# A change to a kernel

A Trainium2 kernel in raw Bass. Each change is traced through the code before it is run; then its result is given, and at the end why.

## The kernel

This version passes the check below. Parts that the changes do not touch are left out, as marked.

~~~python
from contextlib import ExitStack
import concourse.bass as bass
from concourse import mybir
P = 128
ALU = mybir.AluOpType
ACT = mybir.ActivationFunctionType
F32 = mybir.dt.float32
BF16 = mybir.dt.bfloat16
F16 = mybir.dt.float16
I32 = mybir.dt.int32
AX = mybir.AxisListType.X
RMAX = bass.bass_isa.ReduceOp.max
# ... lines 13 to 17 left out
GB = 4
SLOTS = 16
BPW = 3
TILES = 5
def gnn_program(nc, x, adj, weight, bias, node_w, edge_w, W1, out):
    N, D = x.shape
    NB = N // P
    NG = NB // GB
    KD = D // P
    DY = D + 1
# ... lines 28 to 34 stand in the diff
    UW = N // UNITS
    GT = GB * TILES
    EW = TILES * P
    MASK = -(1 << 23)
    TPC = CH // P
    table_h = nc.dram_tensor("table_h", [N, D], F32, kind="Internal").ap()
    table_y = nc.dram_tensor("table_y", [N, DYP], F32, kind="Internal").ap()
    rows = lambda t: t.rearrange("(b p) d -> p b d", p=P)
    x_r, out_r, th_r, ty_r = rows(x), rows(out), rows(table_h), rows(table_y)
    with ExitStack() as ctx:
        def sb(name, shape, dt=F32):
            return ctx.enter_context(nc.sbuf_tensor(name, shape, dt))
        def sem(name):
            return ctx.enter_context(nc.semaphore(name))
        bank = [ctx.enter_context(nc.psum_tensor(f"bank{i}", [P, CH], F32)) for i in range(8)]
        ident = sb("ident", [P, P])
        rhs_g = sb("rhs_g", [P, KD, DY])
        w0 = sb("w0", [P, KD, D])
        w1 = sb("w1", [P, KD, D])
        bias_bc = sb("bias_bc", [P, D])
        eps_t = sb("eps_t", [P, 1])
# ... lines 56 to 58 left out
        x1 = gx[:, :, 0:D]
        logit = sb("logit", [P, NB])
        natt = sb("natt", [P, NB])
        alpha = sb("alpha", [P, NB])
# ... lines 63 to 74 left out
        work = sb("work", [P, WORK])
        def arena(off, *shape, dt=F32):
            n = 1
            for s in shape:
                n *= s
            words = n if dt == F32 else (n + 1) // 2
            v = work[:, off:off + words]
            if dt != F32:
                v = v.bitcast(dt)
            if len(shape) == 2:
                v = v.rearrange("p (a b) -> p a b", a=shape[0])
            if len(shape) == 3:
                v = v.rearrange("p (a b c) -> p a b c", a=shape[0], b=shape[1])
            return v, off + words
        bar = sem("bar")
        bars = {}
        def barrier(eng):
            n = bars.get(eng, 0) + 1
            bars[eng] = n
            eng.drain().then_inc(bar, 1)
            eng.wait_ge(bar, 5 * n)
        def skewed(eng, a, b, b_first=False):
# ... lines 97 to 113 left out
        grp = lambda g: bass.ds(g * GB, GB) if not isinstance(g, int) else slice(g * GB, g * GB + GB)
# ... lines 115 to 205 left out
        def ga_sp(e):
            e.dma_start(hn, th_r).then_inc(A["hn"], 16)
            with e.Fori(0, NB) as i:
                e.wait_ge(A["done"], i + 1)
                e.dma_start(ad, adj[bass.ds(i * P, P), :]).then_inc(A["adj"], 16)
                e.dma_start(xr, x[bass.ds(i * P, P), :]).then_inc(A["x"], 16)
            e.wait_ge(A["done"], NB + 1)
        def ga_dve(d):
            d.sem_inc(A["done"], 1)
            d.sem_inc(A["masked"], 2)
# ... lines 216 to 220 left out
            with d.Fori(0, NB) as i:
                d.wait_ge(A["adj"], 16 * (i + 1))
                d.tensor_scalar(em, ad, 0.0, NEG_BIG, ALU.is_le, ALU.mult)
                d.drain()
                for c in range(NCH):
                    d.wait_ge(A["scores"], NCH * i + c + 1)
                    d.tensor_tensor(em[:, c * CH:(c + 1) * CH], em[:, c * CH:(c + 1) * CH],
                                    bank[c % 2][:, :], ALU.add).then_inc(A["masked"], 1)
# ... lines 229 to 235 left out
                d.drain().then_inc(A["weights"], 1)
# ... lines 237 to 242 left out
                d.wait_ge(A["proj"], i + 1)
                d.scalar_tensor_tensor(x1[:, bass.ds(i, 1), :], bank[7][:, 0:D], sc[:, 4:5], xr, ALU.mult, ALU.add)
                d.drain().then_inc(A["done"], 1)
        def ga_pe(t):
            t.sem_inc(A["stage_free"], 1)
            with t.Fori(0, NB) as i:
# ... lines 249 to 253 left out
                t.sem_inc(A["setT"], 1)
            t.wait_ge(A["setTc"], NB + 1)
            with t.Fori(0, NB) as i:
# ... lines 257 to 262 left out
                for c in range(NCH):
# ... lines 264 to 267 left out
                    last.then_inc(A["scores"], 1)
                t.wait_ge(A["weights"], i + 1)
# ... lines 270 to 284 left out
                add_chunk(NCH - 1).then_inc(A["agg"], 1)
                t.wait_ge(A["aggc"], i + 1)
# ... lines 287 to 292 left out
                last.then_inc(A["proj"], 1)
        def ga_act(a):
            a.sem_inc(A["setTc"], 1)
# ... lines 296 to 300 left out
            with a.Fori(0, NB) as i:
                a.wait_ge(A["gT"], i + 1)
                a.activation(gT.rearrange("p a b -> p (a b)"), bank[2][:, 0:D], ACT.Copy).then_inc(A["gTc"], 1)
                a.wait_ge(A["max"], i + 1)
                a.activation(em, em, ACT.Exp, bias=sc[:, 1:2], accum_out=sc[:, 2:3]).then_inc(A["exp"], 1)
                for c in range(NCH):
                    a.wait_ge(A["pt"], NCH * i + c + 1)
                    a.activation(pt[:, c % 2, :], bank[3 + c % 2][:, :], ACT.Copy).then_inc(A["ptc"], 1)
                a.wait_ge(A["agg"], i + 1)
                a.activation(ag, bank[5][:, 0:D], ACT.Copy).then_inc(A["aggc"], 1)
                a.wait_ge(A["aggT"], i + 1)
                a.activation(agT.rearrange("p a b -> p (a b)"), bank[6][:, 0:D], ACT.Copy).then_inc(A["aggTc"], 1)
        adu, o = arena(0, 2, UNITS, UW)
# ... lines 314 to 322 stand in the diff
        posc, o = arena(o, TILES)
        t16, o = arena(o, 2, GB, SLOTS)
        ia, o = arena(o, GB, SLOTS)
        ib, o = arena(o, GB, SLOTS)
        wf, o = arena(o, GB, SLOTS)
        cf, o = arena(o, GB, SLOTS)
        tp, o = arena(o, GB, SLOTS)
        r1, o = arena(o, GB, SLOTS)
        e48, o = arena(o, GB, BPW * SLOTS)
        s16, o = arena(o, GB, SLOTS)
        nv, o = arena(o, 2, GB)
        nvb, o = arena(o, GB, dt=BF16)
        cnt, o = arena(o, 2, GB, UNITS)
        ends, o = arena(o, 2, GB)
        vt, o = arena(o, GB, 2 * SLOTS + 2, dt=F16)
        oh, o = arena(o, 2 * GT, SLOTS)
        oh = oh.rearrange("p (k n) s -> p k n s", k=2)
        rr, o = arena(o, GT)
        jt, o = arena(o, GT, SLOTS)
# ... lines 342 to 364 stand in the diff
        last_e = sb("last_e", [P, NB])
        bad = sb("bad", [P, NB])
        badc = sb("badc", [P, 2])
        pdum = sb("pdum", [P, 1])
        flag = sb("flag", [P, 1], I32)
        t6b = bank[6][:, :].bitcast(BF16)
        L = {n: sem("fa_" + n) for n in (
            "conv",
            "pack",
            "key",
            "nv",
            "start",
            "m",
            "v",
            "idx",
            "x",
            "xb",
            "ott",
            "otc",
            "exp_g",
            "dot",
# ... lines 386 to 394 stand in the diff
            "proj",
            "x1",
            "flag1")}
        L["adj"] = [[sem(f"fa_adj{n}{h}") for h in range(UNITS)] for n in range(2)]
        L["gat"] = [[sem(f"fa_gat{k}{b}") for b in range(GB)] for k in range(2)]
# ... lines 400 to 425 stand in the diff
                    for h in range(UNITS):
                        e.wait_ge(L["conv"], 2 * UNITS * j + UNITS * n + h + 1)
                        e.dma_start(adu[:, n, h, :], adj[bass.ds((2 * j + 2 + n) * P, P), h * UW:(h + 1) * UW]) \
# ... lines 429 to 470 stand in the diff
                    p.drain()
                    for n in range(GT):
# ... lines 473 to 478 stand in the diff
                    p.drain().then_inc(L["xb"], 1)
            staged(p, body)
        ix = ixf.bitcast(I32)
        def fast_flag(p):
            p.wait_ge(L["flag1"], 1)
            p.partition_all_reduce(badc[:, 1:2], badc[:, 0:1], P, RMAX)
            p.drain()
            p.tensor_copy(flag[:, :], badc[:, 1:2])
            p.drain()
        def general_if(eng, general=None, fast=None):
            f = eng.value_load(flag[0:1, 0:1], min_val=0, max_val=1)
            with eng.If(f > 0):
                if general:
                    general(eng)
                eng.nop()
            with eng.Else():
                if fast:
                    fast(eng)
                eng.nop()
        def fast_pe(t):
# ... lines 499 to 505 stand in the diff
                        t.wait_ge(L["otc"], GB * g + b + 1)
# ... lines 507 to 514 stand in the diff
                            for c in range(3):
                                last = t.matmul(bank[4 + n % 2][:, 0:D], am[:, k, b, q * P:(q + 1) * P],
# ... lines 517 to 613 stand in the diff
                then(d, d.tensor_scalar(ti, ti, KEY - 1, None, ALU.bitwise_and))
                d.tensor_copy(wf, tw)
                then(d, d.tensor_copy(cf, ti))
                then(d, d.tensor_scalar(tp.bitcast(I32), wf.bitcast(I32), MASK, None, ALU.bitwise_and))
                for v in range(BPW):
                    if v + 1 < BPW:
                        d.tensor_tensor(r1, (wf, r1)[v > 0], tp, ALU.subtract)
                    then(d, d.scalar_tensor_tensor(e48[:, :, v * SLOTS:(v + 1) * SLOTS], tp, float(KEY), cf,
                                                   ALU.mult, ALU.add))
# ... lines 623 to 627 left out
                for b in range(GB):
                    d.match_replace(e48[:, b, :], s16[:, b, 0:8], e48[:, b, :], -1.0)
                d.drain()
                for b in range(GB):
                    d.max(s16[:, b, 8:16], e48[:, b, :])
                d.drain()
                d.tensor_scalar(wf, s16, float(KEY), None, ALU.is_ge)
                then(d, d.tensor_copy(ti, s16))
                d.tensor_reduce(nv[:, k, :], wf, AX, ALU.add)
# ... lines 637 to 660 stand in the diff
                    d.wait_ge(L["v"], 2 * g + v + 1)
# ... lines 662 to 668 stand in the diff
                                        bc(rr, [P, GT, SLOTS], 2), ALU.is_equal))
                then(d, d.tensor_tensor(jt, jt, oh[:, k, :, :], ALU.mult))
                then(d, d.tensor_reduce(jj, jt, AX, ALU.add))
                then(d, d.tensor_scalar(jj, jj, float(127 * KEY + N - 1), float(127 * KEY), ALU.min, ALU.subtract))
                then(d, d.tensor_scalar(ix[:, k, :], jj, 0.0, None, ALU.max))
# ... lines 674 to 679 stand in the diff
                    n = b * TILES + q
                    d.wait_ge(L["exp_g"], GT * g + n + 1)
# ... lines 682 to 757 stand in the diff
        s_mx = sem("s_mx")
        s_sq = sem("s_sq")
        s_ys = sem("s_ys")
        s_gm = sem("s_gm")
        s_ysz = sem("s_ysz")
        s_tyo = [sem("s_tyo0"), sem("s_tyo1")]
        s_cc = sem("s_cc")
        s_cd = sem("s_cd")
# ... lines 766 to 777 left out
        def then(d, ins):
            d.drain()
# ... lines 780 to 826 left out
        M = {n: sem("gm_" + n) for n in ("y", "adj", "adj_used", "t", "tc", "nom", "nomc", "alpha")}
        def gm_sp(e):
            e.dma_start(yr, ty_r).then_inc(M["y"], 16)
            with e.Fori(0, NB) as i:
                e.wait_ge(M["t"], NCH * (i + 1))
                e.wait_ge(M["alpha"], i + 1)
                e.dma_start(ad2, adj[bass.ds(i * P, P), :]).then_inc(M["adj"], 16)
        def gm_pe(t):
            t.sem_inc(M["t"], NCH)
            t.wait_ge(M["y"], 16)
            with t.Fori(0, NB) as i:
                t.wait_ge(M["adj"], 16 * (i + 1))
# ... lines 839 to 855 left out
        def gm_act(a):
            a.sem_inc(M["nomc"], 1)
            with a.Fori(0, NB) as i:
                for c in range(NCH):
                    a.wait_ge(M["t"], NCH * (i + 1) + c + 1)
                    a.activation(at2[:, c % 2, :], bank[3 + c % 2][:, :], ACT.Copy).then_inc(M["tc"], 1)
# ... lines 862 to 865 left out
        def gm_dve(d):
            d.sem_inc(M["alpha"], 1)
            with d.Fori(0, NB) as i:
                d.wait_ge(M["adj"], 16 * (i + 1))
                d.tensor_reduce(alpha[:, bass.ds(i, 1)], ad2, AX, ALU.add).then_inc(M["alpha"], 1)
# ... lines 871 to 891 left out
        F["gat"] = [[sem(f"fm_gat{k}{b}") for b in range(GB)] for k in range(2)]
        def fm_pool(p):
# ... lines 894 to 896 left out
            with p.Fori(0, NG // 2) as j:
                for k in (0, 1):
                    g = 2 * j + k
                    p.wait_ge(F["idx"], g + 1)
# ... lines 901 to 903 left out
                    for n in range(GT):
                        p.indirect_dma_start(gt2[:, k, n, :], None, table_y,
                                             bass.IndirectOffsetOnAxis(ix2[:, k, n:n + 1], 0)) \
                            .then_inc(F["gat"][k][n // TILES], 16)
        def fm_dve(d):
            d.sem_inc(F["m"], 2)
            d.wait_ge(F["const"], 1)
            with d.Fori(0, NG // 2) as j:
                for k in (0, 1):
# ... lines 913 to 917 left out
                    d.drain().then_inc(F["idx"], 1)
# ... lines 919 to 923 left out
        def fm_pe(t):
            t.sem_inc(F["t"], 2)
            t.sem_inc(F["nom"], 2 * GB)
            t.wait_ge(F["const"], 1)
            with t.Fori(0, NG // 2) as j:
                for k in (0, 1):
                    g = 2 * j + k
                    for b in range(GB):
# ... lines 932 to 938 left out
                        t.wait_ge(F["gat"][k][b], 8 * TILES * (g - k) + 16 * TILES)
# ... lines 940 to 944 left out
        def fm_act(a):
            a.sem_inc(F["tc"], 2)
            a.sem_inc(F["nomc"], 2)
            with a.Fori(0, NG // 2) as j:
                for k in (0, 1):
                    g = 2 * j + k
                    for b in range(GB):
                        a.wait_ge(F["t"], GB * g + b + 3)
                        a.wait_ge(F["nom"], GB * g + 2 * GB + b - 1)
                        a.activation(otf[:, b % 2, :, :],
                                     bank[6 + b % 2][:, :].bitcast(BF16)[:, 0:EW].rearrange("p (q n) -> p q n", q=TILES),
                                     ACT.Copy).then_inc(F["tc"], 1)
                        a.wait_ge(F["nom"], GB * g + 2 * GB + b + 1)
                        a.activation(nom[:, at(g * GB + b), :], bank[4 + b % 2][:, 0:DY], ACT.Copy)
                        a.activation(fs[:, b % 2, :], bank[4 + b % 2][:, 0:D], ACT.Square,
                                     accum_out=S0[:, at(g * GB + b)])
                        a.drain().then_inc(F["nomc"], 1)
        S0, DN, RD, S4, WW, NN, TA, SS1, FF, S5, F3, U1, U2, U3, U4 = (cs(k) for k in range(15))
        den = nom[:, :, D]
# ... lines 964 to 1015 left out
        def _(e):
            e.dma_start(ew, edge_w.rearrange("(c p) d -> p c d", p=P)).then_inc(s_w, 16)
            e.dma_start(nw, node_w.rearrange("(c p) d -> p (c d)", p=P), allow_slow_non_contiguous=True).then_inc(s_w, 16)
            e.dma_start(w0[:, :, :], weight.rearrange("(c p) d -> p c d", p=P)).then_inc(s_w, 16)
            e.dma_start(w1[:, :, :], W1.rearrange("(c p) d -> p c d", p=P)).then_inc(s_w, 16)
            e.dma_start(bias_bc[:, :], bias.rearrange("(a d) -> a d", a=1).broadcast_to([P, D])).then_inc(s_w, 16)
            def load(g, k):
                e.wait_ge(f0.x_used, g + 1)
                e.dma_start(xs[:, k, :, :], x_r[:, grp(g), :]).then_inc(f0.x_in[k], 16)
            def store(g, k):
                e.wait_ge(f0.h, GB * (g + 1))
                e.dma_start(th_r[:, grp(g), :], hs[:, k, :, :]).then_inc(s_th, 16)
                e.wait_ge(s_th, 16 * (g + 1))
                e.sem_inc(s_stored, 1)
            e.sem_inc(s_stored, 2)
            for n in range(2):
                for h in range(UNITS):
                    e.dma_start(adu[:, n, h, :], adj[n * P:(n + 1) * P, h * UW:(h + 1) * UW]).then_inc(L["adj"][n][h], 16)
# ... lines 1034 to 1040 left out
            def store_y(g, k):
                e.wait_ge(s_ys, g + 1)
                e.dma_start(ty_r[:, grp(g), :], ys[:, k, :, :]).then_inc(s_tyo[k], 16)
            for g in range(NG):
                store_y(g, g % 2)
            for k in (0, 1):
                e.wait_ge(s_tyo[k], 16 * NG // 2)
# ... lines 1048 to 1050 left out
            for g in range(NG):
                e.wait_ge(s_o, GB * (g + 1))
                e.dma_start(out_r[:, grp(g), :], x1[:, grp(g), :]).then_inc(s_out, 16)
            e.wait_ge(s_out, 16 * NG)
        @block.gpsimd
        def _(p):
# ... lines 1057 to 1072 left out
            p.sem_inc(s_restfree, 2)
# ... lines 1074 to 1094 left out
        def _(a):
            a.sem_inc(f0.x_used, 2)
# ... lines 1097 to 1108 left out
            def hi(g, k):
                for b in range(GB):
                    a.wait_ge(f0.prod, GB * (g + 2) + b + 1)
                    a.activation(gx_b[:, at(g * GB + b), 0:D], bank[2 + b][:, 0:D], ACT.Copy).then_inc(s_hi, 1)
# ... lines 1113 to 1127 left out
            def mx_out(g, k):
# ... lines 1129 to 1133 left out
                a.sem_inc(f1.prod_used, 1)
            a.sem_inc(f1.prod_used, 1)
# ... lines 1136 to 1160 left out
        def _(t):
            for f in (f0, f1):
                t.sem_inc(f.t, 2 * GB)
                t.sem_inc(f.prod, 2 * GB)
# ... lines 1165 to 1191 left out
        def _(d):
# ... lines 1193 to 1200 left out
            for f in (f0, f1):
                d.sem_inc(f.hT, 1)
            d.sem_inc(f0.prod_used, 1)
# ... lines 1204 to 1207 left out
            def rest(g, k):
                d.wait_ge(s_restfree, g + 1)
                for b in range(GB):
                    d.wait_ge(s_hi, GB * g + b + 1)
                    d.tensor_tensor(res[:, k, b, :], bank[2 + b][:, 0:D], gx_b[:, at(g * GB + b), 0:D],
                                    ALU.subtract).then_inc(s_rest, 1)
# ... lines 1214 to 1264 left out
~~~

## The check

Each version is built for the chip and then run in the instruction-level simulator with its race detector on. The run must end, and the outputs must be finite and agree with the reference within bounds. A version can fail by a data race, a semaphore race, a deadlock, NaN or inf, wrong values, a read of memory that it has not written, or a refusal by the build. The simulator fills memory that was never written with NaN and refuses most reads of bytes that still belong to an earlier tile.

## Change 1, to the kernel above

~~~diff
--- before.py
+++ after.py
@@ -28,7 +28,7 @@
     DYP = DY + 3
     CH = 512
     NCH = N // CH
-    WORK = 29800
+    WORK = 30500
     KEY = 256
     BITS = N // KEY
     UNITS = 2
@@ -314,9 +314,9 @@
         abf, o = arena(o, UNITS, UW, dt=BF16)
         gat, o = arena(o, 2 * GT, D)
         gat = gat.rearrange("p (k n) d -> p k n d", k=2)
-        key, o = arena(o, 2, KEY)
         wid, o = arena(o, BITS, P, dt=BF16)
-        idb = wid[:, 0, :]
+        idb, o = arena(o, P, dt=BF16)
+        iokb, o = arena(o, KEY, dt=BF16)
         upper, o = arena(o, P, dt=BF16)
         iow, o = arena(o, EW, dt=F16)
         iok, o = arena(o, KEY)
@@ -342,23 +342,23 @@
         jj, o = arena(o, GT)
         ixf, o = arena(o, 2, GT)
         ee, o = arena(o, 2, GT)
-        e3, o = arena(o, GT, 4, dt=BF16)
-        ohe, o = arena(o, GT * 3, SLOTS, dt=BF16)
-        ohe = ohe.rearrange("p (n q) s -> p n q s", q=3)
         es, o = arena(o, GB, SLOTS)
         sm, o = arena(o, 6, GB)
-        pr, o = arena(o, 2, GB, SLOTS)
-        p3, o = arena(o, GB * 3, SLOTS, dt=BF16)
-        p3 = p3.rearrange("p (b q) s -> p b q s", q=3)
+        pr, o = arena(o, GB, SLOTS)
+        m3, o = arena(o, GB, 4, dt=BF16)
         pe_, o = arena(o, GT)
-        aT, o = arena(o, 2, KD, P)
-        ot, o = arena(o, GT, P, dt=BF16)
-        am1, o = arena(o, EW, dt=BF16)
+        ot, o = arena(o, GT, P)
+        otp, o = arena(o, GT, P)
+        am1, o = arena(o, 2, EW, dt=BF16)
+        print("arena", o)
         assert o <= WORK, o
         xr2 = xs
         flat = front[:, :, :].rearrange("p a n -> p (a n)")
         am = flat[:, 2 * GB * D:2 * GB * D + GB * EW].bitcast(BF16).rearrange("p (k b e) -> p k b e", k=2, b=GB)
-        otp = flat[:, 2 * GB * D + GB * EW:2 * GB * D + GB * EW + 2 * EW].rearrange("p (k q n) -> p k q n", k=2, q=TILES)
+        spare = flat[:, 2 * GB * D + GB * EW:]
+        key = spare[:, 0:2 * KEY].rearrange("p (a b) -> p a b", a=2)
+        aT = spare[:, 2 * KEY:2 * KEY + 2 * D].rearrange("p (k c n) -> p k c n", k=2, c=KD)
+        oe = spare[:, 2 * KEY + 2 * D:2 * KEY + 2 * D + GT * SLOTS].rearrange("p (n s) -> p n s", s=SLOTS)
         junk = fs[:, :, :]
         idx = sb("idx", [P, NB * TILES], I32)
         first_e = sb("first_e", [P, NB])
@@ -386,9 +386,11 @@
             "ohe",
             "es",
             "smax",
+            "m3",
             "pexp",
-            "p3",
-            "pb",
+            "mx",
+            "den",
+            "less",
             "otp",
             "agg",
             "aggc",
@@ -400,26 +402,32 @@
         def fast_constants(p):
             p.iota(iow, pattern=[[1, EW]], base=0, channel_multiplier=0, allow_small_or_imprecise_dtypes=True)
             p.iota(iok, pattern=[[1, KEY]], base=0, channel_multiplier=0, allow_small_or_imprecise_dtypes=True)
+            p.drain()
             p.iota(posc, pattern=[[P, TILES]], base=0, channel_multiplier=1, allow_small_or_imprecise_dtypes=True)
             p.memset(wid, 0.0)
+            p.tensor_copy(idb, ident[:, :])
+            p.tensor_copy(iokb, iok)
             p.memset(upper, 1.0)
             p.memset(bad[:, :], 0.0)
             p.drain()
             for m in range(BITS):
-                p.affine_select(out=wid[:, m, :], in_=wid[:, m, :], compare_op=ALU.not_equal, fill=float(1 << m),
+                p.affine_select(out=wid[:, m, :], in_=wid[:, m, :], compare_op=ALU.not_equal, fill=float(KEY << m),
                                 base=0, pattern=[[-1, P]], channel_multiplier=1)
             p.affine_select(out=upper, in_=upper, compare_op=ALU.is_gt, fill=0.0, base=0, pattern=[[1, P]],
                             channel_multiplier=-1)
             p.drain()
         def staged(eng, body):
-            body((0, 0), None, None)
-            body((1, 1), (0, 0), None)
-            with eng.Fori(0, (NG - 2) // 2) as j:
+            def step(n):
+                stage = lambda d: (n - d, (n - d) % 2) if 0 <= n - d < NG else None
+                body(stage(0), stage(1), stage(2), stage(3))
+            for n in range(3):
+                step(n)
+            with eng.Fori(0, (NG - 3) // 2) as j:
                 for k in (0, 1):
                     g = 2 * j + k
-                    body((g + 2, k), (g + 1, 1 - k), (g, k))
-            body(None, (NG - 1, 1), (NG - 2, 0))
-            body(None, None, (NG - 1, 1))
+                    body((g + 3, 1 - k), (g + 2, k), (g + 1, 1 - k), (g, k))
+            for n in range(3 + (NG - 3) // 2 * 2, NG + 3):
+                step(n)
         def fast_load(e):
             with e.Fori(0, (NB - 2) // 2) as j:
                 for n in range(2):
@@ -429,42 +437,49 @@
                             .then_inc(L["adj"][n][h], 16)
         def fast_act(a):
             a.sem_inc(L["otc"], 1)
-            a.sem_inc(L["aggc"], GB)
-            def body(wd, ls, at_):
-                for b in range(GB):
+            def body(wd, ls, at_, ag_):
+                def conv(u):
                     if wd:
                         g, k = wd
-                        if b == 0 and not isinstance(g, int):
-                            a.wait_ge(L["nv"], g - 1)
-                        for h in range(UNITS):
-                            a.wait_ge(L["adj"][b % 2][h], 16 * (2 * g + b // 2 + 1))
-                            a.wait_ge(L["pack"], UNITS * GB * g + UNITS * b + h + 1)
-                            a.activation(abf[:, h, :], adu[:, b % 2, h, :], ACT.Copy,
-                                         accum_out=cnt[:, k, b, h:h + 1]).then_inc(L["conv"], 1)
+                        b, h = u // UNITS, u % UNITS
+                        a.wait_ge(L["adj"][b % 2][h], 16 * (2 * g + b // 2 + 1))
+                        a.wait_ge(L["pack"], UNITS * GB * g + UNITS * b + h + 1)
+                        a.activation(abf[:, h, :], adu[:, b % 2, h, :], ACT.Copy,
+                                     accum_out=cnt[:, k, b, h:h + 1]).then_inc(L["conv"], 1)
+                if wd and not (isinstance(wd[0], int) and wd[0] < 2):
+                    a.wait_ge(L["nv"], wd[0] - 1)
+                for b in range(GB):
                     if at_:
                         g, k = at_
                         if b == 0:
-                            a.wait_ge(L["otp"], GB * g + GB)
+                            a.wait_ge(L["otp"], g + 1)
                         a.wait_ge(L["ott"], GB * g + b + 1)
                         a.activation(ot[:, b * TILES:(b + 1) * TILES, :],
                                      t6b[:, 0:EW].rearrange("p (q n) -> p q n", q=TILES),
                                      ACT.Copy).then_inc(L["otc"], 1)
+                    if ag_:
+                        g, k = ag_
+                        a.wait_ge(L["agg"], GB * g + b + 2 * GB + 1)
+                        a.wait_ge(L["proj"], GB * g + b + 1)
+                        a.activation(aT[:, b % 2, :, :].rearrange("p c n -> p (c n)"), bank[4 + b % 2][:, 0:D],
+                                     ACT.Copy).then_inc(L["aggc"], 1)
+                    conv(b)
+                for u in range(GB, UNITS * GB):
+                    conv(u)
                 if at_:
                     g, k = at_
                     a.wait_ge(L["smax"], g + 1)
-                    a.activation(pr[:, 0, :, :], es, ACT.Exp).then_inc(L["pexp"], 1)
                     for b in range(GB):
-                        a.wait_ge(L["agg"], GB * g + b + 9)
-                        a.wait_ge(L["proj"], GB * g + b + 1)
-                        a.activation(aT[:, b % 2, :, :].rearrange("p c n -> p (c n)"), bank[4 + b % 2][:, 0:D],
-                                     ACT.Copy).then_inc(L["aggc"], 1)
+                        a.activation(pr[:, b, :], es[:, b, :], ACT.Exp, bias=sm[:, 1, b:b + 1],
+                                     accum_out=sm[:, 2, b:b + 1])
+                    a.drain().then_inc(L["den"], 1)
+                    a.wait_ge(L["less"], g + 1)
+                    a.activation(pe_, ee[:, 1, :], ACT.Exp).then_inc(L["pexp"], 1)
             staged(a, body)
         def fast_pool(p):
-            def body(wd, ls, at_):
+            def body(wd, ls, at_, ag_):
                 if ls:
                     g, k = ls
-                    p.wait_ge(L["x1"], GB * g + GB)
-                    p.dma_start(xr2[:, k, :, :], x_r[:, grp(g), :]).then_inc(L["x"], 16)
                     p.wait_ge(L["agg"], GB * g + GB)
                     p.wait_ge(L["idx"], g + 1)
                     p.tensor_tensor(pdum[:, :], eps_t[:, :], eps_t[:, :], ALU.add)
@@ -473,6 +488,8 @@
                         p.indirect_dma_start(gat[:, k, n, :], None, table_h,
                                              bass.IndirectOffsetOnAxis(ix[:, k, n:n + 1], 0)) \
                             .then_inc(L["gat"][k][n // TILES], 16)
+                    p.wait_ge(L["x1"], GB * g + GB)
+                    p.dma_start(xr2[:, k, :, :], x_r[:, grp(g), :]).then_inc(L["x"], 16)
                     p.wait_ge(L["x"], 16 * (g + 1))
                     for b in range(GB):
                         p.tensor_tensor(xr2[:, k, b, :], xr2[:, k, b, :], bias_bc[:, :], ALU.add)
@@ -499,7 +516,28 @@
             t.sem_inc(L["pack"], UNITS)
             t.sem_inc(L["agg"], 2 * GB)
             t.sem_inc(L["proj"], 2)
-            def body(wd, ls, at_):
+            def body(wd, ls, at_, ag_):
+                def pack(u):
+                    if wd:
+                        g, k = wd
+                        b, h = u // UNITS, u % UNITS
+                        if h == 0:
+                            t.wait_ge(L["key"], GB * g + b + 1)
+                            t.matmul(bank[b % 2][:, 0:KEY], idb, iokb, start=True, stop=False)
+                        t.wait_ge(L["conv"], UNITS * GB * g + UNITS * b + h + 1)
+                        for m in range(BITS // UNITS):
+                            mm = h * BITS // UNITS + m
+                            last = t.matmul(bank[b % 2][:, 0:KEY], wid[:, mm, :], abf[:, h, m * KEY:(m + 1) * KEY],
+                                            start=False, stop=(mm == BITS - 1))
+                        last.then_inc(L["pack"], 1)
+                def proj(b):
+                    g, k = ag_
+                    t.wait_ge(L["aggc"], GB * g + b + 1)
+                    t.wait_ge(L["x1"], GB * g + 2 * GB + b)
+                    for c in range(KD):
+                        last = t.matmul(bank[7][:, 0:D], aT[:, b % 2, c, :], w0[:, c, :],
+                                        start=(c == 0), stop=(c == KD - 1))
+                    last.then_inc(L["proj"], 1)
                 for b in range(GB):
                     if at_:
                         g, k = at_
@@ -507,8 +545,41 @@
                         for q in range(TILES):
                             last = t.transpose(t6b[:, q * P:(q + 1) * P], am[:, k, b, q * P:(q + 1) * P], idb)
                         last.then_inc(L["ott"], 1)
-                        if b == 0:
-                            t.wait_ge(L["aggc"], GB * g + GB)
+                    if ag_:
+                        g, k = ag_
+                        t.wait_ge(L["otp"], g + 2)
+                        if b >= 2:
+                            t.wait_ge(L["aggc"], GB * g + b - 1)
+                        for c in range(KD):
+                            for q in range(TILES):
+                                n = b * TILES + q
+                                last = t.matmul(bank[4 + b % 2][:, c * P:(c + 1) * P],
+                                                gat[:, k, n, c * P:(c + 1) * P], otp[:, n, :],
+                                                start=(q == 0), stop=(q == TILES - 1))
+                        last.then_inc(L["agg"], 1)
+                        if b:
+                            proj(b - 1)
+                    pack(b)
+                    if ls and b == 1:
+                        t.wait_ge(L["nv"], ls[0] + 1)
+                        t.matmul(bank[2][:, 0:GB], upper, nvb, start=True, stop=True).then_inc(L["start"], 1)
+                if ag_:
+                    proj(GB - 1)
+                if ls:
+                    g, k = ls
+                    for b in range(GB):
+                        t.wait_ge(L["m"], GB * g + b + 1)
+                        for q in range(TILES):
+                            last = t.matmul(bank[2 + b // 2][:, ((b % 2) * TILES + q) * 33:
+                                                             ((b % 2) * TILES + q) * 33 + 33],
+                                            am[:, k, b, q * P:(q + 1) * P], vt[:, b, 0:33], start=True, stop=True)
+                        if b % 2:
+                            last.then_inc(L["v"], 1)
+                if at_ and ag_:
+                    t.wait_ge(L["aggc"], GB * ag_[0] + GB)
+                for b in range(GB):
+                    if at_:
+                        g, k = at_
                         for q in range(TILES):
                             n = b * TILES + q
                             t.wait_ge(L["dot"], GT * g + n + 1)
@@ -517,97 +588,46 @@
                                                 gx_b[:, at(g * GB + b), c * D:(c + 1) * D],
                                                 start=(c == 0), stop=(c == 2))
                             last.then_inc(L["exp_g"], 1)
-                    if wd:
-                        g, k = wd
-                        t.wait_ge(L["key"], GB * g + b + 1)
+                    if b in (1, 2):
                         for h in range(UNITS):
-                            t.wait_ge(L["conv"], UNITS * GB * g + UNITS * b + h + 1)
-                            for m in range(BITS // UNITS):
-                                mm = h * BITS // UNITS + m
-                                last = t.matmul(bank[b % 2][:, 0:KEY], wid[:, mm, :],
-                                                abf[:, h, m * KEY:(m + 1) * KEY],
-                                                start=(mm == 0), stop=(mm == BITS - 1))
-                            last.then_inc(L["pack"], 1)
-                if ls:
-                    g, k = ls
-                    t.wait_ge(L["nv"], g + 1)
-                    t.wait_ge(L["x1"], GB * g + GB)
-                    t.matmul(bank[7][:, 0:GB], upper, nvb, start=True, stop=True).then_inc(L["start"], 1)
-                    for b in range(GB):
-                        t.wait_ge(L["m"], GB * g + b + 1)
-                        for q in range(TILES):
-                            last = t.matmul(bank[2 + b // 2][:, ((b % 2) * TILES + q) * 33:
-                                                             ((b % 2) * TILES + q) * 33 + 33],
-                                            am[:, k, b, q * P:(q + 1) * P], vt[:, b, 0:33], start=True, stop=True)
-                        if b % 2:
-                            last.then_inc(L["v"], 1)
+                            pack(GB + (b - 1) * UNITS + h)
                 if at_:
                     g, k = at_
                     t.wait_ge(L["ohe"], g + 1)
                     t.wait_ge(L["otc"], GB * g + GB + 1)
-                    t.wait_ge(L["x1"], GB * g + 2 * GB)
                     for b in range(GB):
                         for q in range(TILES):
                             n = b * TILES + q
-                            last = t.matmul(bank[7][:, b * 48:b * 48 + 48], ot[:, n, :],
-                                            ohe[:, n, :, :].rearrange("p q s -> p (q s)"),
+                            last = t.matmul(bank[2][:, b * SLOTS:(b + 1) * SLOTS], ot[:, n, :], oe[:, n, :],
                                             start=(q == 0), stop=(q == TILES - 1))
                     last.then_inc(L["es"], 1)
-                    t.wait_ge(L["p3"], g + 1)
-                    if ls:
-                        t.wait_ge(L["idx"], g + 2)
-                    for b in range(GB):
-                        for q in range(TILES):
-                            n = (b % 2) * TILES + q
-                            last = t.matmul(bank[2 + b // 2][:, n * 48:n * 48 + 48], am[:, k, b, q * P:(q + 1) * P],
-                                            p3[:, b, :, :].rearrange("p q s -> p (q s)"), start=True, stop=True)
-                        if b % 2:
-                            last.then_inc(L["pb"], 1)
-                    def proj(b):
-                        t.wait_ge(L["aggc"], GB * g + GB + b + 1)
-                        t.wait_ge(L["x1"], GB * g + 2 * GB + b)
-                        for c in range(KD):
-                            last = t.matmul(bank[7][:, 0:D], aT[:, b % 2, c, :], w0[:, c, :],
-                                            start=(c == 0), stop=(c == KD - 1))
-                        last.then_inc(L["proj"], 1)
-                    for b in range(GB):
-                        t.wait_ge(L["gat"][k][b], 8 * TILES * (g - k) + 16 * TILES)
-                        t.wait_ge(L["otp"], GB * g + GB + b + 1)
-                        if b >= 2:
-                            t.wait_ge(L["aggc"], GB * g + b + 3)
-                        for c in range(KD):
-                            for q in range(TILES):
-                                last = t.matmul(bank[4 + b % 2][:, c * P:(c + 1) * P],
-                                                gat[:, k, b * TILES + q, c * P:(c + 1) * P], otp[:, b % 2, q, :],
-                                                start=(q == 0), stop=(q == TILES - 1))
-                        last.then_inc(L["agg"], 1)
-                        if b:
-                            proj(b - 1)
-                    proj(GB - 1)
+                    t.wait_ge(L["m3"], g + 1)
+                    for n in range(GT):
+                        last = t.matmul(bank[3][:, n * 4:n * 4 + 3], am[:, k, n // TILES, n % TILES * P:
+                                                                        (n % TILES + 1) * P],
+                                        m3[:, n // TILES, 0:3], start=True, stop=True)
+                    last.then_inc(L["mx"], 1)
             staged(t, body)
         def fast_dve(d):
             d.sem_inc(L["key"], 2)
             d.sem_inc(L["dot"], 2)
-            d.sem_inc(L["otp"], GB)
+            d.sem_inc(L["otp"], 1)
             d.sem_inc(L["x1"], 2 * GB)
             bc = lambda v, shape, axis: v.unsqueeze(axis).broadcast_to(shape)
             def keys(g, k, pair):
                 bs = (2 * pair, 2 * pair + 1)
                 for b in bs:
                     d.wait_ge(L["pack"], UNITS * GB * g + UNITS * (b + 1) + UNITS)
-                    d.scalar_tensor_tensor(key[:, b % 2, :], bank[b % 2][:, 0:KEY], float(KEY), iok, ALU.mult,
-                                           ALU.add).then_inc(L["key"], 1)
+                    d.max(t16[:, k, b, 0:8], bank[b % 2][:, 0:KEY])
                 d.drain()
                 for b in bs:
-                    d.max(t16[:, k, b, 0:8], key[:, b % 2, :])
-                d.drain()
-                for b in bs:
-                    d.match_replace(key[:, b % 2, :], t16[:, k, b, 0:8], key[:, b % 2, :], -1.0)
+                    d.match_replace(key[:, b % 2, :], t16[:, k, b, 0:8], bank[b % 2][:, 0:KEY], -1.0) \
+                        .then_inc(L["key"], 1)
                 d.drain()
                 for b in bs:
                     d.max(t16[:, k, b, 8:16], key[:, b % 2, :])
                 d.drain()
-            def edge_list(g, k):
+            def edge_list(g, k, ag_):
                 ti, tw = ia.bitcast(I32), ib.bitcast(I32)
                 then(d, d.tensor_copy(ti, t16[:, k, :, :]))
                 then(d, d.tensor_scalar(tw, ti, 8, None, ALU.logical_shift_right))
@@ -637,24 +657,34 @@
                 then(d, d.tensor_scalar(tw, ti, 8, None, ALU.logical_shift_right))
                 d.tensor_copy(nvb, nv[:, k, :])
                 d.tensor_reduce(alpha[:, grp(g)], cnt[:, k, :, :], AX, ALU.add)
+                d.tensor_copy(tp, tw)
                 d.drain().then_inc(L["nv"], 1)
-                then(d, d.tensor_scalar(ti, ti, KEY - 1, None, ALU.bitwise_and))
-                then(d, d.tensor_copy(tp, tw))
+                d.tensor_scalar(ti, ti, KEY - 1, None, ALU.bitwise_and)
+                d.tensor_tensor(sm[:, 5, :], alpha[:, grp(g)], nv[:, k, :], ALU.not_equal)
+                then(d, d.tensor_scalar(tw, tp.bitcast(I32), 23, None, ALU.logical_shift_right))
                 d.tensor_copy(vt[:, :, SLOTS:2 * SLOTS], ti)
-                then(d, d.tensor_scalar(tw, tp.bitcast(I32), 23, None, ALU.logical_shift_right))
                 d.tensor_copy(vt[:, :, 0:SLOTS], tw)
-                d.tensor_tensor(sm[:, 5, :], alpha[:, grp(g)], nv[:, k, :], ALU.not_equal)
+                if ag_:
+                    new_x(*ag_, 0)
                 d.wait_ge(L["start"], g + 1)
-                then(d, d.tensor_copy(ends[:, 0, :], bank[7][:, 0:GB]))
+                then(d, d.tensor_copy(ends[:, 0, :], bank[2][:, 0:GB]))
                 d.tensor_copy(vt[:, :, 2 * SLOTS:2 * SLOTS + 1].rearrange("p b o -> p (b o)"), ends[:, 0, :])
+                d.tensor_copy(first_e[:, grp(g)], ends[:, 0, :])
                 then(d, d.tensor_tensor(ends[:, 1, :], ends[:, 0, :], nv[:, k, :], ALU.add))
-                d.tensor_copy(first_e[:, grp(g)], ends[:, 0, :])
                 d.tensor_copy(last_e[:, grp(g)], ends[:, 1, :])
                 d.scalar_tensor_tensor(bad[:, grp(g)], ends[:, 1, :], float(EW), sm[:, 5, :], ALU.is_gt, ALU.max)
-                for b in range(GB):
-                    then(d, d.tensor_scalar(am1, iow, ends[:, 1, b:b + 1], None, ALU.is_lt))
-                    d.scalar_tensor_tensor(am[:, k, b, :], iow, ends[:, 0, b:b + 1], am1, ALU.is_ge, ALU.mult)
+                d.tensor_scalar(am1[:, 0, :], iow, ends[:, 1, 0:1], None, ALU.is_lt)
+                for b in range(GB):
+                    if b + 1 < GB:
+                        d.tensor_scalar(am1[:, 1 - b % 2, :], iow, ends[:, 1, b + 1:b + 2], None, ALU.is_lt)
+                    if b == 0:
+                        d.drain()
+                    d.scalar_tensor_tensor(am[:, k, b, :], iow, ends[:, 0, b:b + 1], am1[:, b % 2, :],
+                                           ALU.is_ge, ALU.mult)
                     d.drain().then_inc(L["m"], 1)
+                if ag_:
+                    new_x(*ag_, 1)
+                    new_x(*ag_, 2)
                 for v in range(2):
                     half = slice(v * GT // 2, (v + 1) * GT // 2)
                     sel = bank[2 + v][:, 0:33 * GT // 2].rearrange("p (n s) -> p n s", s=33)
@@ -662,7 +692,10 @@
                     d.tensor_tensor(rr[:, half].rearrange("p (b q) -> p b q", q=TILES), bc(posc, [P, 2, TILES], 1),
                                     sel[:, :, 32].rearrange("p (b q) -> p b q", q=TILES), ALU.subtract)
                     d.tensor_copy(jt[:, half, :], sel[:, :, SLOTS:2 * SLOTS])
-                    d.drain()
+                d.drain()
+                for v in range(2):
+                    half = slice(v * GT // 2, (v + 1) * GT // 2)
+                    sel = bank[2 + v][:, 0:33 * GT // 2].rearrange("p (n s) -> p n s", s=33)
                     d.scalar_tensor_tensor(jt[:, half, :], sel[:, :, 0:SLOTS], float(KEY), jt[:, half, :], ALU.mult,
                                            ALU.add)
                 then(d, d.tensor_tensor(oh[:, k, :, :], bc(iok[:, 0:SLOTS], [P, GT, SLOTS], 1),
@@ -674,6 +707,8 @@
                 d.tensor_copy(idx[:, bass.ds(g * GT, GT) if not isinstance(g, int) else slice(g * GT, g * GT + GT)],
                               ix[:, k, :])
                 d.drain().then_inc(L["idx"], 1)
+                if ag_:
+                    new_x(*ag_, 3)
             def dots(g, k, b):
                 d.wait_ge(L["gat"][k][b], 8 * TILES * (g - k) + 16 * TILES)
                 for q in range(TILES):
@@ -682,76 +717,64 @@
                     d.tensor_tensor_reduce(out=junk[:, n % 2, :], in0=gat[:, k, n, :], in1=bank[4 + n % 2][:, 0:D],
                                            scale=1.0, scalar=0.0, op0=ALU.mult, op1=ALU.add,
                                            accum_out=ee[:, 0, n:n + 1]).then_inc(L["dot"], 1)
-            def scores(g, k):
+            def by_slot(g, k):
                 d.drain()
-                e = ee[:, 0, :]
-                r = ee[:, 1, :]
-                then(d, d.tensor_copy(e3[:, :, 0], e))
-                then(d, d.tensor_tensor(r, e, e3[:, :, 0], ALU.subtract))
-                then(d, d.tensor_copy(e3[:, :, 1], r))
-                then(d, d.tensor_tensor(e3[:, :, 2], r, e3[:, :, 1], ALU.subtract))
-                d.tensor_tensor(ohe, bc(oh[:, k, :, :], [P, GT, 3, SLOTS], 2),
-                                bc(e3[:, :, 0:3], [P, GT, 3, SLOTS], 3), ALU.mult)
+                d.tensor_tensor(oe, oh[:, k, :, :], bc(ee[:, 0, :], [P, GT, SLOTS], 2), ALU.mult)
                 d.drain().then_inc(L["ohe"], 1)
-                sp = bank[7][:, 0:GB * 48].rearrange("p (b q s) -> p b q s", b=GB, q=3)
-                then(d, d.tensor_tensor(pr[:, 1, :, :], bc(iok[:, 0:SLOTS], [P, GB, SLOTS], 1),
-                                        bc(nv[:, k, :], [P, GB, SLOTS], 2), ALU.is_ge))
+                d.tensor_tensor(pr, bc(iok[:, 0:SLOTS], [P, GB, SLOTS], 1),
+                                bc(nv[:, k, :], [P, GB, SLOTS], 2), ALU.is_ge)
+            def weights(g, k):
                 d.wait_ge(L["es"], g + 1)
-                then(d, d.scalar_tensor_tensor(es, pr[:, 1, :, :], -1e30, sp[:, :, 2, :], ALU.mult, ALU.add))
-                then(d, d.tensor_tensor(es, es, sp[:, :, 1, :], ALU.add))
-                then(d, d.tensor_tensor(es, es, sp[:, :, 0, :], ALU.add))
+                then(d, d.scalar_tensor_tensor(es, pr, -1e30, bank[2][:, 0:GB * SLOTS].rearrange(
+                    "p (b s) -> p b s", s=SLOTS), ALU.mult, ALU.add))
                 then(d, d.tensor_reduce(sm[:, 0, :], es, AX, ALU.max))
-                d.tensor_tensor(es, es, bc(sm[:, 0, :], [P, GB, SLOTS], 2), ALU.subtract)
+                d.tensor_scalar(sm[:, 1, :], sm[:, 0, :], -1.0, None, ALU.mult)
+                then(d, d.tensor_copy(m3[:, :, 0], sm[:, 0, :]))
                 d.drain().then_inc(L["smax"], 1)
+                then(d, d.tensor_tensor(sm[:, 4, :], sm[:, 0, :], m3[:, :, 0], ALU.subtract))
+                then(d, d.tensor_copy(m3[:, :, 1], sm[:, 4, :]))
+                d.tensor_tensor(m3[:, :, 2], sm[:, 4, :], m3[:, :, 1], ALU.subtract)
+                d.drain().then_inc(L["m3"], 1)
+                d.wait_ge(L["den"], g + 1)
+                then(d, d.reciprocal(sm[:, 4, :], sm[:, 2, :]))
+                d.tensor_tensor(sm[:, 3, :], sm[:, 4, :], natt[:, grp(g)], ALU.mult)
+                d.wait_ge(L["mx"], g + 1)
+                then(d, d.tensor_reduce(ee[:, 1, :], bank[3][:, 0:4 * GT].rearrange("p (n s) -> p n s", s=4)[:, :, 0:3],
+                                        AX, ALU.add))
+                d.tensor_tensor(ee[:, 1, :], ee[:, 0, :], ee[:, 1, :], ALU.subtract)
+                d.drain().then_inc(L["less"], 1)
+                d.wait_ge(L["agg"], GB * g + 2 * GB)
                 d.wait_ge(L["pexp"], g + 1)
-                pf, pq = pr[:, 0, :, :], pr[:, 1, :, :]
-                d.tensor_reduce(sm[:, 1, :], pf, AX, ALU.add)
-                then(d, d.tensor_copy(p3[:, :, 0, :], pf))
-                then(d, d.tensor_tensor(pq, pf, p3[:, :, 0, :], ALU.subtract))
-                then(d, d.tensor_copy(p3[:, :, 1, :], pq))
-                d.tensor_tensor(p3[:, :, 2, :], pq, p3[:, :, 1, :], ALU.subtract)
-                d.drain().then_inc(L["p3"], 1)
-                then(d, d.reciprocal(sm[:, 2, :], sm[:, 1, :]))
-                d.tensor_tensor(sm[:, 3, :], sm[:, 2, :], natt[:, grp(g)], ALU.mult)
-                for v in range(2):
-                    half = slice(v * GT // 2, (v + 1) * GT // 2)
-                    sel = bank[2 + v][:, 0:48 * GT // 2].rearrange("p (n q s) -> p n q s", q=3, s=SLOTS)
-                    d.wait_ge(L["pb"], 2 * g + v + 1)
-                    then(d, d.tensor_tensor(jt[:, half, :], sel[:, :, 2, :], oh[:, k, half, :], ALU.mult))
-                    for q in (1, 0):
-                        then(d, d.tensor_tensor(pbt, sel[:, :, q, :], oh[:, k, half, :], ALU.mult))
-                        then(d, d.tensor_tensor(jt[:, half, :], jt[:, half, :], pbt, ALU.add))
-                then(d, d.tensor_reduce(pe_, jt, AX, ALU.add))
-                for b in range(GB):
-                    d.wait_ge(L["agg"], GB * g + b + 7)
-                    for q in range(TILES):
-                        n = b * TILES + q
-                        d.tensor_scalar(otp[:, b % 2, q, :], ot[:, n, :], pe_[:, n:n + 1], None, ALU.mult)
-                    d.drain().then_inc(L["otp"], 1)
-                    if b:
-                        new_x(g, k, b - 1)
-                new_x(g, k, GB - 1)
+                d.tensor_tensor(otp, ot, bc(pe_, [P, GT, P], 2), ALU.mult)
+                d.drain().then_inc(L["otp"], 1)
             def new_x(g, k, b):
                 d.wait_ge(L["xb"], g + 1)
                 d.wait_ge(L["proj"], GB * g + b + 3)
                 d.scalar_tensor_tensor(x1[:, at(g * GB + b), :], bank[7][:, 0:D], sm[:, 3, b:b + 1],
                                        xr2[:, k, b, :], ALU.mult, ALU.add).then_inc(L["x1"], 1)
-            def body(wd, ls, at_):
-                for pair in range(2):
-                    if at_:
-                        dots(*at_, 2 * pair)
-                        dots(*at_, 2 * pair + 1)
-                    if wd:
-                        keys(*wd, pair)
+            def body(wd, ls, at_, ag_):
                 if ls:
-                    edge_list(*ls)
+                    edge_list(*ls, ag_)
+                elif ag_:
+                    for b in range(GB):
+                        new_x(*ag_, b)
                 if at_:
-                    scores(*at_)
+                    dots(*at_, 0)
+                    dots(*at_, 1)
+                if wd:
+                    keys(*wd, 0)
+                if at_:
+                    dots(*at_, 2)
+                    dots(*at_, 3)
+                    by_slot(*at_)
+                if wd:
+                    keys(*wd, 1)
+                if at_:
+                    weights(*at_)
             staged(d, body)
             d.drain()
             then(d, d.tensor_reduce(badc[:, 0:1], bad[:, :], AX, ALU.max))
             d.drain().then_inc(L["flag1"], 1)
-        pbt = junk[:, :, :].rearrange("p a b -> p (a b)")[:, 0:GT // 2 * SLOTS].rearrange("p (n s) -> p n s", s=SLOTS)
         mx, o = arena(0, NB, D)
         ys, o = arena(o, 2, GB, DYP)
         assert o <= WORK, o
~~~

### Trace

1. Hunks in order.
 - WORK goes from 29800 to 30500.
 - `key` leaves the arena; `idb` and `iokb` become their own tiles.
 - `e3`, `ohe` and `p3` go. `pr` shrinks, `m3` is new, `ot` and `otp` become full f32 tiles, `am1` gets two slots. `key`, `aT` and `oe` move into `spare` of `front`.
 - Semaphores: "p3" and "pb" go; "m3", "mx", "den" and "less" come.
 - `fast_constants` fills `idb` and `iokb`; `wid` now carries `KEY << m`.
 - `staged` has four stages.
 - Act, Pool, PE and DVE bodies are reordered. Banks: 0/1 pack, 2 start/v/es, 3 v/mx, 4/5 exp_g and agg, 6 transposes, 7 proj.
 - `scores` splits into `by_slot` and `weights`; `pbt` goes.

2. Space. N and D are not printed. N=4096, D=256 is a consistent guess: adu 8192, abf 2048, gat 10240, wid 1024, idb 64, iokb 128, upper 64, iow 320, iok 256 and posc 5 give 22341. Then t16 through cnt add 794 (23135), ends 8, vt 68, oh 640, rr 20, jt 320, jj 20, ixf 40 and ee 40 give 24291. Then es 64, sm 24, pr 64, m3 8, pe_ 20, ot 2560, otp 2560 and am1 640 give 30231. That is 269 words below 30500, or 1076 bytes. The size of `front` and the SBUF total are left out, so neither can be formed. With that D, `spare` must hold 512+512+320=1344 words.

3. Constants. Are `iok` and `ident` ready? A new `p.drain()` follows `iok` and precedes `tensor_copy(iokb, iok)`. The writer of `ident` is left out. The values 256<<15 and 0..255 are exact in bf16, and the pack sum stays below 2^24, exact in fp32. The bank therefore holds KEY*word+index, what `key` held before.

4. `staged`, with NG=8: Python steps 0, 1, 2; the Fori makes two trips, steps 3–4 and 5–6; the tail is range(7, 11), steps 7–10. At k=0 stage 0 is (g+3, 1), and its parity agrees. Stages at step n: wd=n, ls=n-1, at=n-2, ag=n-3. So wd is None from step 8, while at runs through step 9.

5. Can pack and keys stall each other? `key` starts at 2, so blocks 0 and 1 pack freely. Block 2 waits key≥4g+3, from `keys(wd,0)`, which follows dots 0 and 1. PE issues exp_g for b=0 and 1 before `pack(4)`. DVE's dots 2 need exp_g b=2, issued after pack 4 and 5, whose keys have come. No cycle there. Reusing bank b%2 waits for `match_replace`, the last reader of the bank; it and `max` each read one PSUM input, which is legal.

6. Does the agg chain stall? At step 3, proj(0) is issued at b=1 and new_x(0) waits proj≥3; it stands before `d.wait_ge(L["start"], g + 1)`. PE issues start after pack(1). proj(1) needs x1≥9, given by new_x(0). proj(2) needs x1≥10, from new_x(1) after the m loop, which waits on nothing from PE. proj(3) needs new_x(2), also before DVE's v wait. Only then does PE meet the m waits and send v. The order is consistent.

7. Banks 2 and 3. Start waits nv(ls), after the previous step's es read on DVE. v waits m, after `ends` was read. es waits ohe, after the edge list's reads. mx waits m3, later still. Banks 4 and 5: agg waits otp≥g+2, after all dots of that group; exp_g follows `aggc` ≥ 4*ag+4. These hold.

8. Buffers across steps. `otp` is rewritten after agg≥4g+8, so all earlier groups' aggs are done. `ot` is rewritten by Act after otp≥g+1, which DVE posts after es and its own reads. `gat[k]` is regathered at agg≥4g+4, so group g-2 is finished. `xr2[k]` is reloaded at x1≥4g+4, after new_x of g-2. `am[k]` is rewritten after DVE's earlier mx wait. All are ordered by printed lines.

9. `key` in `front`: might step 0 overwrite phase-0 data still being read? The lines between the phases are left out, so this stays open. `am` in the same storage already relied on some ordering, but it was written one step later.

10. Same-engine order on DVE. The edge list: `am1[0]` and `am1[1]` are written, then drained at b==0; each later slot is written before that trip's drain and read on the next. Clean. The `rr` and `jt` halves have one drain before the second loop. Clean.

11. `by_slot`: after `d.drain().then_inc(L["ohe"], 1)` it issues `d.tensor_tensor(pr, ..., ALU.is_ge)` with no drain. `weights` opens with `d.wait_ge(L["es"], g + 1)` and then `scalar_tensor_tensor(es, pr, -1e30, ...)`, which reads `pr`. What lies between? In steps 2–7 `keys(*wd, 1)` does, and its first `d.drain()` completes the `pr` write. At step 8 wd is None, so the sequence is `by_slot(6)`, then `weights(6)`, with no drain.

12. Could the es wait cover it? es is posted by PE after ohe≥7, and ohe was incremented by the drain before the `pr` instruction. The wait therefore says nothing of `pr`. The removed line was `then(d, d.tensor_tensor(pr[:, 1, :, :], ...))`, which did drain. The Trainium skill's VectorE page states that the automatic pipeline drain does not make a same-engine read-after-write safe and that a semaphore or an intervening op removes the stale read. A wait is a sequencer instruction, not such an op. The hazard repeats at step 9 with group 7.

13. The remaining `weights` lines: sm[:,3] is drained by the `then` on the mx reduce before new_x in the next step; m3 and ee[:,1] are drained before their increments; Act's den and pexp come after smax and less. No further fault appears.

14. Weighing. The semaphore counts and bank hand-offs close. One fault is on every schedule: in the two tail steps with an at stage but without a wd stage, `pr` is written and read on VectorE with nothing ordering the pair. The SBUF total and the phase boundary are unseen, lesser risks. The forecast is that the race detector reports `pr` at step 8, a data race.

Verdict before the run: it fails with a data race (chance of passing: 14 in 100).

### Result

The version failed with a data race.

~~~text
RaceCondition: Single-core race (core 0)
READ(work) without proper synchronization with prior op WRITE(work) which is DVE instruction #1157, but this READ is only synchronized with DVE instructions through #1156.
Prior Instruction I-7489 : DVE TensorTensor out=[dt.float32@work_set+24379:[[30500, 128], [1, 64]]] in=[dt.float32@work_set+22080:[[30500, 128], [0, 4], [1, 16]], dt.float32@work_set+23109:[[30500, 128], [1, 4], [0, 16]]] op=AluOpType.is_ge 
Current Instruction I-7491 : DVE TensorScalarPtr wait:S[fa_es]>=7 out=[dt.float32@work_set+24291:[[30500, 128], [1, 64]]] in=[dt.float32@work_set+24379:[[30500, 128], [1, 64]], -1000000000000000000000000000000, dt.float32@bank2_set:[[512, 128], [1, 64]]] op0=AluOpType.mult reverse0=False op1=AluOpType.add reverse1=False apply_transpose=False is_tensor_scalar_addr=False is_scalar_tensor_tensor=True is_tensor_tensor_scan=False negate_second_output=False 
~~~

## Trying a fix

Steps 11 and 12 found this. The prior write, DVE #1157 at `work_set+24379`, is the `is_ge` into `pr`; the reader, under `fa_es` >= 7, is `weights(6)` at step 8, synchronized only through #1156. A repair must drain after the write in `by_slot`.

~~~diff
--- before.py
+++ after.py
@@ -722,6 +722,6 @@
                 d.tensor_tensor(oe, oh[:, k, :, :], bc(ee[:, 0, :], [P, GT, SLOTS], 2), ALU.mult)
                 d.drain().then_inc(L["ohe"], 1)
-                d.tensor_tensor(pr, bc(iok[:, 0:SLOTS], [P, GB, SLOTS], 1),
-                                bc(nv[:, k, :], [P, GB, SLOTS], 2), ALU.is_ge)
+                then(d, d.tensor_tensor(pr, bc(iok[:, 0:SLOTS], [P, GB, SLOTS], 1),
+                                        bc(nv[:, k, :], [P, GB, SLOTS], 2), ALU.is_ge))
             def weights(g, k):
                 d.wait_ge(L["es"], g + 1)
~~~

`then` drains right after the `pr` write, so `weights` reads it settled at steps 8 and 9, whether or not `keys` stands between. No count, tile or semaphore changes, and the drain waits on no other engine. The run got through the steady steps. What remains is a second fault in the last three steps, in the hand-over of `work` and `front` to the left-out phase, or in the values. A pass is likely. Chance of passing: 80 in 100.

The patched version passed the check.

The message names the race at step 8, and the pass with only this drain added bears the cause out; that step 9 repeats it is read from the code. The patched version was not run on a chip. The patch cures the fault and keeps the whole change. Its drain repeats work where `keys(*wd, 1)` follows. "A repair must drain after the write in `by_slot`" is too strict: the write could also move ahead of `d.drain().then_inc(L["ohe"], 1)`, or the drain could open `weights`.

## Why change 1 failed

The deciding rule, from the Trainium skill's VectorE page, is that the automatic pipeline drain does not make a same-engine read-after-write safe. Before the change, `then(...)` around the mask write supplied the explicit drain. On a chip the es round trip through PE would probably let 64 elements land first, but nothing guarantees it; not run, so harm is unclear.

The trace in hindsight. Steps 11 and 12 decided it, and the message and the run of the patched version agree.

The guess N=4096, D=256 in step 2 is borne out by the message: `iok` at 22080, `nv` at 23109, `es` at 24291 and `pr` at 24291+64+24=24379 all match the trace's layout. The build also accepted the space, which step 2 left open for lack of the size of `front`.

Step 9 rested on left-out lines. The patched version keeps `key` in `spare` and passed, so the simulator raises nothing there; that settles nothing about the chip. Step 3's writer of `ident` is likewise unseen.

To carry over. When a drained write is split off and left after the drain that posts a semaphore, check its reader in the pipeline's tail steps too, where the stage whose drain covered it no longer runs. A wait fed by the earlier increment does not order the later write.
